# A change to a kernel

A Trainium2 kernel in raw Bass. Each change is traced through the code before it is run; then its result is given, and at the end why.

## The inputs

From the reference program:

~~~python
kernel_name = 'mk_gnn_ffn_d1_gnn_r8_481e9d'
~~~

The reference program's inputs, by name, type and shape:

~~~text
x: float32 [12500, 256]
src: int32 [200000]
dst: int32 [200000]
edge_weight: float32 [200000]
L0_gnn_W1: float32 [256, 256]
L0_gnn_b1: float32 [256]
L0_gnn_W2: float32 [256, 256]
L0_gnn_b2: float32 [256]
L0_ffn_W1: float32 [256, 1024]
L0_ffn_b1: float32 [1024]
L0_ffn_Wg: float32 [1024, 8]
L0_ffn_bg: float32 [8]
L0_ffn_Wd: float32 [8, 1024, 256]
L0_ffn_bd: float32 [8, 256]
~~~

## The kernel

This version passes the check below. Parts that the changes do not touch are left out, as marked.

~~~python
import concourse.bass as bass
from concourse import mybir
from contextlib import ExitStack
P = 128
def bass_gnn_then_routed_ffn(
    nc: bass.Bass,
    x: bass.AP,
    src: bass.AP,
    dst: bass.AP,
    edge_weight: bass.AP,
    gnn_W1: bass.AP,
    gnn_b1: bass.AP,
    gnn_W2: bass.AP,
    gnn_b2: bass.AP,
    ffn_W1: bass.AP,
    ffn_b1: bass.AP,
    ffn_Wg: bass.AP,
    ffn_bg: bass.AP,
    ffn_Wd: bass.AP,
    ffn_bd: bass.AP,
    out: bass.AP,
):
    f32, i32, i16 = mybir.dt.float32, mybir.dt.int32, mybir.dt.int16
    ALU, ACT, AX = mybir.AluOpType, mybir.ActivationFunctionType, mybir.AxisListType
    N, C = x.shape
    E = dst.shape[0]
    HID = ffn_W1.shape[1]
    NX = ffn_Wg.shape[1]
    KC = C // P
    KH = HID // P
    T = 4
    GE = T * P
    W = 96
    SLOTS = 8
    HALF = SLOTS // 2
    ITERS = -(-E // (GE * SLOTS))
    NG = ITERS * SLOTS
    NH = NG // HALF
    NB = -(-N // P)
# ... lines 40 to 46 stand in the diff
    HA = (NB - LATE) // 2
    CLEAR = AGG * 17 // 32
    GCH = -(-NG // P)
    AHEAD = 4
    TBL = NG + AHEAD * HALF
    FULL_ROWS = E // GE
    LAST_EDGES = E - FULL_ROWS * GE
    FIRST_GATHERS = [max(1, -(-(E - (NG - 1 - u) * GE) // P)) if E < (NG - u) * GE else T for u in range(HALF)]
    FEWER = [T - n for n in FIRST_GATHERS] + [0] * HALF
    BODY = (GCH - 1) * P
    TAILG = NG - BODY
    NT = NB + NX - 1
    QB = 4
    RING = 2 * QB
    LB = 7
    PAY = HID + C
    FAR = float(NT * P)
    PG = P + NX
    PERB = 512 // PG
    FUSED = 2 * PERB
    EPS = 1e-5
    PACK = 14
    KWIN = (N - 1) // W
    LNT = 7
    LNR = LNT * P
    LNC = NB // LNT
    RAWI = LNC // 2 + 1
    LNSHORT = LNC * LNR - N
    assert NH - 1 + LEAD >= NB and LATE + 2 * HA == NB
    assert SLOTS == 2 * HALF and HALF == 4 and NB < 256 and NPAD < (1 << PACK)
    assert NB % (2 * LB) == 0 and C + (KH - FUSED) * P <= 512 and 0 < TAILG <= 32 and FULL_ROWS > BODY
# ... lines 78 to 84 left out
    with ctx:
# ... lines 86 to 91 left out
        aggT = sb("aggT", [P, KC, AGG])
# ... lines 93 to 97 left out
        S = sb("S", [P, HALF, T, W])
# ... lines 99 to 103 left out
        wg1 = sb("wg1", [P, KC, C])
        wg2 = sb("wg2", [P, KC, C])
        w1 = sb("w1", [P, KC, HID])
        identg = sb("identg", [P, KH, PG])
        b1col = sb("b1col", [P, KH])
        brow = sb("brow", [P, 2 * C + NX])
        zb = sb("zb", [P, C])
        ident = sb("ident", [P, P])
        flip = sb("flip", [P, P])
        ones = sb("ones", [P, P])
        upto = sb("upto", [P, P])
        zeros = sb("zeros", [P, KC, P])
        stage = sb("stage", [P, KC, P])
# ... lines 117 to 119 left out
        HT = work[:, 0:HID].rearrange("p (k n) -> p k n", k=KH)
        hid = work[:, HID:2 * HID].rearrange("p (k n) -> p k n", k=KH)
        payh = work[:, 2 * HID:3 * HID]
        w0 = 3 * HID
        xnT = work[:, w0:w0 + C].rearrange("p (k n) -> p k n", k=KC)
        xn2, x1, xb = (work[:, w0 + C * n:w0 + C * (n + 1)] for n in (1, 2, 3))
# ... lines 126 to 128 left out
        bstat = sb("bstat", [P, 6])
        bmv = sb("bmv", [P, 2])
        bstd = sb("bstd", [P, 2])
        lgpart = sb("lgpart", [P, 2, NX])
        LG = sb("LG", [P, NB + DEPTH + 1, NX])
        lgflat = LG[:, :, :].rearrange("p b e -> p (b e)")
        lg0 = 0
        def of_logits(*shape):
# ... lines 137 to 141 left out
            assert lg0 <= (NB + DEPTH + 1) * NX
# ... lines 143 to 171 left out
        def gate(n):
            return rflat[:, n * NB * NX:(n + 1) * NB * NX].rearrange("p (b e) -> p b e", e=NX)
        def per_node(n):
            return rflat[:, 7 * NB * NX + n * NB:7 * NB * NX + (n + 1) * NB]
        wdk = flat[:, 0:NX * KH * C].rearrange("p (k xc) -> p k xc", k=KH)
        o1 = NX * KH * C
# ... lines 178 to 186 left out
        HTx = work[:, 0:2 * HID].rearrange("p (b k n) -> p b k n", b=2, k=KH)
        assert KC == 2 and max(o3 + QB * PAY, o4 + NRING * LB * NT) <= KC * AGG and 6 * RW + 8 * GCH <= KC * AGG
        assert 8 * GCH * P <= 16 * C and 7 * NB * NX + 16 * NB <= SLOTS * T * C
        pA = ps("pA", [P, 2, 512])
        pZ = ps("pZ", [P, 512])
        pT = ps("pT", [P, 512])
        pB = ps("pB", [P, 1024])
        pC = ps("pC", [P, 1024])
        pOV = pZ[:, C:C + KC * W]
# ... lines 196 to 199 left out
        pLG = pZ[:, C + KC * W:C + KC * W + NX]
        def group_sum(u):
            at = u % 2 * C
            return pA[:, u // 2, at:at + KC * W]
# ... lines 204 to 250 left out
        s_elu = [sem(f"elu_ready_{l}") for l in range(2)]
        s_free = [sem(f"elu_store_done_{l}") for l in range(2)]
# ... lines 253 to 255 left out
        s_xb = sem("x_block_loaded")
        s_tick = sem("dve_tick_step")
        s_var2 = sem("block_variance_ready")
        s_std2 = sem("block_std_ready")
        s_xn2 = sem("block_normalised")
        s_xT = sem("block_transposed")
        s_xTc = sem("block_transpose_copied")
        s_hT = sem("hidden_ready")
        s_hb = sem("hidden_biased")
        s_gelu = sem("hidden_activated")
        s_log = sem("logits_ready")
        s_lgp = sem("logits_parts_ready")
        s_lg = sem("logits_copied")
# ... lines 269 to 273 left out
        s_dlog = sem("logits_less_max_ready")
        s_gexp = sem("gate_exp_ready")
        s_oh = sem("choice_ready")
        s_rank = sem("ranks_ready")
# ... lines 278 to 309 left out
        class Steps:
            def __init__(self, eng, semaphore):
                self.eng, self.sem, self.base, self.n = eng, semaphore, 0, 0
            def then(self, ins, own=False):
                self.n += 1
                ins.then_inc(self.sem, 1)
                (hold if own else need)(self.eng, self.sem, self.base + self.n)
        def within(value, low, high):
            return nc.s_assert_within(value, low, high, skip_runtime_bounds_check_because=
                                      "windows end at the group's largest dst, which is below the number of nodes")
# ... lines 320 to 326 left out
        def flows(k, j):
            return not isinstance(j, int) or j - k < NB
# ... lines 329 to 341 left out
        def _(sp):
# ... lines 343 to 358 left out
            for to, frm in ((wg1, gnn_W1), (wg2, gnn_W2), (w1, ffn_W1),
                            (identg[:, :, P:PG], ffn_Wg)):
                sp.dma_start(to[:, :, :], frm.rearrange("(k p) n -> p k n", p=P)).then_inc(s_w, 16)
            for at, frm in ((0, gnn_b1), (C, gnn_b2), (2 * C, ffn_bg)):
                n = frm.shape[0]
                sp.dma_start(brow[:, at:at + n], frm.rearrange("(a n) -> a n", a=1).to_broadcast([P, n]))\
                  .then_inc(s_w, 16)
            with nc.allow_non_contiguous_dma(reason="1024 bias values, once"):
                sp.dma_start(b1col[:, :], ffn_b1.rearrange("(k p) -> p k", p=P)).then_inc(s_w, 16)
            sp.sem_inc(s_free[0], 1)
            sp.wait_ge(s_elu[0], 2)
            sp.sem_inc(s_free[0], 1)
            with sp.Fori(0, NB) as b:
                sp.wait_ge(s_elu[0], b + 3)
                sp.dma_start(h1_d[block_of(b), :], hout).then_inc(s_h1st, 16)
                sp.wait_ge(s_h1st, 16 * (b + 1))
                sp.sem_inc(s_free[0], 1)
            sp.sem_inc(s_free[1], 1)
            sp.sem_inc(s_payfree, 1)
            sp.wait_ge(s_elu[1], 1)
            def load_x(j):
                if isinstance(j, int) and j == 0:
                    sp.dma_start(xb[0:LAST, :], x[(NB - 1) * P:N, :]).then_inc(s_xb, 16)
                else:
                    sp.dma_start(xb, x[block_of(j), :]).then_inc(s_xb, 16)
            load_x(0)
            def blocks_io(j, load=None, x1_rows=True, hidden_rows=True):
                if x1_rows or load is not None:
                    sp.wait_ge(s_elu[1], j + 2)
                if load is not None:
                    load()
                if x1_rows:
                    sp.dma_start(pay_d[block_of(j - 1), HID:PAY], x1).then_inc(s_x1st, 16)
                    sp.wait_ge(s_x1st, 16 * j)
                sp.sem_inc(s_free[1], 1)
                sp.wait_ge(s_payc, j + 2)
                if hidden_rows:
                    sp.dma_start(pay_d[block_of(j - DEPTH), 0:HID], payh).then_inc(s_payst, 16)
                    sp.wait_ge(s_payst, 16 * (j - DEPTH + 1))
                sp.sem_inc(s_payfree, 1)
            for j in range(DEPTH):
                blocks_io(j, lambda: load_x(j), x1_rows=j > 0, hidden_rows=False)
            with sp.Fori(DEPTH, NB) as j:
                blocks_io(j, lambda: load_x(j))
            for j in range(NB, NB + DEPTH):
                blocks_io(j, x1_rows=j == NB)
            sp.wait_ge(s_stage[1], NB + 1)
            for k in range(KH):
                sp.dma_start(wdk[:, k, :].rearrange("p (x c) -> p x c", x=NX),
                             ffn_Wd[:, k * P:(k + 1) * P, :].rearrange("x p c -> p x c")).then_inc(s_wd, 16)
            sp.dma_start(bd, ffn_bd.rearrange("x (a c) -> a (x c)", a=1).to_broadcast([P, NX * C])).then_inc(s_wd, 16)
# ... lines 410 to 415 left out
        def _(pool):
# ... lines 417 to 419 left out
            pool.memset(ones[:, :], 1.0).then_inc(s_const, 1)
            pool.memset(zeros[:, :, :], 0.0).then_inc(s_const, 1)
            pool.wait_ge(s_const, 2)
            pool.affine_select(out=ident[:, :], in_=ones[:, :], compare_op=ALU.is_equal, fill=0.0, base=0,
                               pattern=[[-1, P]], channel_multiplier=1).then_inc(s_const, 1)
            pool.affine_select(out=flip[:, :], in_=ones[:, :], compare_op=ALU.is_equal, fill=0.0, base=-(P - 1),
# ... lines 426 to 499 left out
        def _(act):
            def copy_table(n):
# ... lines 502 to 505 left out
                act.activation((tsrc, twgt, tdst)[n // GCH][:, :, at:at + cnt],
                               pB[:, (n % 2) * 512:(n % 2 + 1) * 512].rearrange("p (t g) -> p t g", t=T)[:, :, 0:cnt],
                               ACT.Copy).then_inc(s_tcopied, 1)
            act.wait_ge(s_const, 2)
            act.activation(aggT[:, 1, CLEAR:], zeros[:, 0, 0:1].to_broadcast([P, AGG - CLEAR]), ACT.Copy)\
               .then_inc(s_aggclear, 1)
            for n in range(3 * GCH):
                copy_table(n)
            act.wait_ge(s_const, NCONST)
            act.wait_ge(s_grow, 1)
            act.wait_ge(s_tcopied, 3 * GCH)
            act.activation(aggT[:, 0, :], zeros[:, 0, 0:1].to_broadcast([P, AGG]), ACT.Copy).then_inc(s_aggclear, 1)
            def stage_block(layer, j, h):
                act.wait_ge(s_add[layer], HALF * h + HALF)
                hold(act, s_z[layer], j + 1)
                act.activation(stage[:, :, :], aggT[:, :, block_of(j)],
                               ACT.Copy).then_inc(s_stage[layer], 1)
            def exponent(layer, j):
                act.wait_ge(s_zb[layer], j + 2)
                act.wait_ge(s_elu[layer], j + 1)
                act.activation(zneg[:, :], zb[:, :], ACT.Relu, scale=-1.0).then_inc(s_zneg[layer], 1)
                act.wait_ge(s_zneg[layer], j + 1)
                act.activation(zexp[:, :], zneg[:, :], ACT.Exp, scale=-1.0).then_inc(s_zexp[layer], 1)
            def tick1(j, h):
                if flows(0, j):
                    stage_block(0, j, h)
                exponent(0, j)
                if flows(0, j):
                    hold(act, s_stage[0], j + 2)
                    act.activation(aggT[:, :, block_of(j)], zeros[:, :, :], ACT.Copy).then_inc(s_blkclear, 1)
            def tick2(j, h):
                if flows(0, j):
# ... lines 538 to 556 stand in the diff
                at = c * LNR - ((c + 3) >> 4) * LNSHORT - ((c + 2) >> 4) * LNR
                return bass.ds(at if isinstance(c, int) else nc.s_assert_within(
                    at, 0, N - LNR, skip_runtime_bounds_check_because="the last chunk ends at the last row"), LNR)
            def load_chunk(c, buf):
                act.dma_start(xc[buf], x[chunk_rows(c), :].rearrange("(p t) f -> p t f", t=LNT)).then_inc(s_xin, 16)
            def row_root(pair, s):
                act.wait_ge(s_var, pair + 1)
                act.activation(std[:, s:s + 2, :], mv[:, s:s + 2, :, 1], ACT.Sqrt, bias=epsc[:, :]).then_inc(s_std, 1)
            def row_normalise(pair, s):
                act.wait_ge(s_nmr, pair + 1)
                for n in range(2):
                    for t in range(T):
                        last = act.activation(rows[:, s + n, t, :], rows[:, s + n, t, :], ACT.Identity,
                                              bias=nmr[:, s + n, t:t + 1], scale=rstd[:, s + n, t:t + 1])
                    last.then_inc(s_na, 1)
            def chunk_root(c):
                act.wait_ge(s_xvar, c + 1)
                act.activation(xstd[:, :], xmv[:, :, 1], ACT.Sqrt, bias=epsc[:, :]).then_inc(s_xstd, 1)
            def chunk_normalise(c, buf):
                act.wait_ge(s_xnmr, c + 1)
                for t in range(LNT):
                    last = act.activation(xc[buf][:, t, :], xc[buf][:, t, :], ACT.Identity,
                                          bias=xnmr[:, t:t + 1], scale=xrstd[:, t:t + 1])
                last.then_inc(s_xna, 1)
            def chunk_store(c, buf):
                hold(act, s_xna, c + 1)
                act.dma_start(xn_d[chunk_rows(c), :].rearrange("(p t) f -> p t f", t=LNT), xc[buf])\
                   .then_inc(s_xst, 16)
            row_root(0, 0)
# ... lines 586 to 591 left out
            chunk_root(0)
            def raw_half(i, half, with_chunk):
                h = 2 * i + half
                ahead = (1 - half) * HALF
                if with_chunk:
                    hold(act, s_xst, 16 * h + 1)
                    load_chunk(h + 1, 1 - half)
                row_root(2 * h + 2, ahead)
                row_normalise(2 * h + 2, ahead)
                if with_chunk:
                    chunk_normalise(h, half)
                    chunk_store(h, half)
                    chunk_root(h + 1)
                row_root(2 * h + 3, ahead + 2)
                row_normalise(2 * h + 3, ahead + 2)
            with act.Fori(0, LNC // 2) as i:
                for half in range(2):
                    raw_half(i, half, True)
            for half in range(2):
                raw_half(RAWI - 1, half, False)
            act.wait_ge(s_xin, 16 * (LNC + 1))
            act.preload_act_table(ACT.Exp)
            for layer in range(2):
                with act.Fori(0 if layer else RAWI, ITERS) as i:
                    for half in range(2):
                        h = 2 * i + half
                        _, start, end = half_flags(act, layer, h)
                        ticks(act, start, end, lambda j: (tick1, tick2)[layer](j, h))
                _, start, end = half_flags(act, layer, NH)
# ... lines 621 to 632 stand in the diff
            for c in range(NB // LB):
                n = c % NRING
                need(act, s_lmm, c - NRING + 1)
                act.wait_ge(s_in, c + 1)
                for k in range(LB):
                    last = act.activation(tile_is[:, n, k, :], in_tile[n][:, k, :], ACT.Copy,
                                          scale=NUM[:, c * LB + k:c * LB + k + 1])
                last.then_inc(s_tile, 1)
            act.wait_ge(s_gT, 1)
            act.activation(stage[0:NB, 0, :], pG, ACT.Copy).then_inc(s_gTc, 1)
            def copy_half(t, b2):
                act.wait_ge(s_eT, t + 1)
                act.wait_ge(s_y, t + 1)
                act.activation(HTx[:, b2, 0:KH // 2, :],
                               (pB, pC)[b2][:, 0:512].rearrange("p (k n) -> p k n", k=KH // 2),
                               ACT.Copy).then_inc(s_eTa, 1)
            with act.Fori(0, NT // 2) as i:
                for b2 in range(2):
                    copy_half(2 * i + b2, b2)
            copy_half(NT - 1, 0)
        @block.vector
        def _(dve):
            v = nc.vector
            tc = Steps(dve, s_tchain)
            tc.then(v.memset(epsc[:, :], EPS))
            v.memset(aggT[:, 1, 0:CLEAR], 0.0).then_inc(s_aggclear, 1)
            def stage_idx(layer, h, at):
                to = idx[:, bass.ds(at, 1), :, :].rearrange("p a g t -> p (a g) t")
                v.tensor_copy(to, tsrc[:, :, bass.ds(h * HALF, HALF)].rearrange("p t g -> p g t"))\
# ... lines 662 to 696 left out
            v.tensor_copy(identg[:, :, 0:P], ident[:, :].unsqueeze(1).to_broadcast([P, KH, P])).then_inc(s_const, 1)
# ... lines 698 to 706 left out
            def overflow(layer, g, base):
                ws, we = overflow_windows(dve, g)
                with dve.If(ws < we):
                    with dve.Fori(ws, we) as w:
# ... lines 711 to 721 left out
                        v.tensor_tensor(far, far, pOV.rearrange("p (k n) -> p k n", k=KC), ALU.add)\
# ... lines 723 to 740 left out
            def add_group(layer, h, u, base):
# ... lines 742 to 744 left out
                v.tensor_tensor(to, to, group_sum(u).rearrange("p (k n) -> p k n", k=KC), ALU.add)\
# ... lines 746 to 749 left out
            def row_statistics(pair, s, value):
                for n in range(2):
                    dve.wait_ge(s_gath[0][s + n], value - 16 * FEWER[s + n])
                    for t in range(T):
                        last = v.bn_stats(stats[:, s + n, t, :], rows[:, s + n, t, :])
                last.then_inc(s_st, 1)
                hold(dve, s_st, pair + 1)
                for n in range(2):
                    for t in range(T):
                        last = v.bn_aggr(mv[:, s + n, t, :], stats[:, s + n, t, :])
                last.then_inc(s_var, 1)
            def row_scales(pair, s):
                dve.wait_ge(s_std, pair + 1)
                v.reciprocal(rstd[:, s:s + 2, :], std[:, s:s + 2, :]).then_inc(s_rstd, 1)
                dve.wait_ge(s_rstd, pair + 1)
                v.scalar_tensor_tensor(out=nmr[:, s:s + 2, :], in0=mv[:, s:s + 2, :, 0], scalar=-1.0,
                                       in1=rstd[:, s:s + 2, :], op0=ALU.mult, op1=ALU.mult).then_inc(s_nmr, 1)
            def chunk_statistics(c, buf):
                dve.wait_ge(s_xin, 16 * (c + 1))
                for t in range(LNT):
                    last = v.bn_stats(xstats[:, t, :], xc[buf][:, t, :])
                last.then_inc(s_xs, 1)
                hold(dve, s_xs, c + 1)
                for t in range(LNT):
                    last = v.bn_aggr(xmv[:, t, :], xstats[:, t, :])
                last.then_inc(s_xvar, 1)
            def chunk_scales(c):
                dve.wait_ge(s_xstd, c + 1)
                v.reciprocal(xrstd[:, :], xstd[:, :]).then_inc(s_xrstd, 1)
                dve.wait_ge(s_xrstd, c + 1)
                v.scalar_tensor_tensor(out=xnmr[:, :], in0=xmv[:, :, 0], scalar=-1.0, in1=xrstd[:, :],
                                       op0=ALU.mult, op1=ALU.mult).then_inc(s_xnmr, 1)
            def z_biased(layer, j):
# ... lines 783 to 788 stand in the diff
                dve.wait_ge(s_zneg[layer], j + 1)
                v.tensor_scalar(zb[:, :], zb[:, :], 0.0, None, ALU.max).then_inc(s_eln[layer], 1)
                if layer == 0:
                    dve.wait_ge(s_free[0], j + 1)
                dve.wait_ge(s_eln[layer], j + 1)
                dve.wait_ge(s_zexp[layer], j + 2)
                return v.scalar_tensor_tensor(out=to, in0=zexp[:, :], scalar=-1.0, in1=zb[:, :],
                                              op0=ALU.add, op1=ALU.add)
            def tick1(j):
                z_biased(0, j)
                elu(0, j, hout).then_inc(s_elu[0], 1)
            bc = Steps(dve, s_tick)
            def logits_before(j):
                dve.wait_ge(s_payc, j + 1)
                dve.wait_ge(s_log, j + 1)
                v.tensor_reduce(lgpart[:, 0, :], pF[:, :, :, P:PG].rearrange("p b c e -> p e b c"),
                                axis=AX.XY, op=ALU.add)
                v.tensor_tensor(lgpart[:, 1, :], pLG, brow[:, 2 * C:2 * C + NX], ALU.add).then_inc(s_lgp, 1)
# ... lines 807 to 843 stand in the diff
            dve.wait_ge(s_grow, 1)
            LOr, HIr, NVf, INC, STA = grow(1, i32), grow(0), grow(2), grow(3), grow(4)
            tc.then(v.tensor_copy(LOr[:, 0:NG], pROW[0]))
            tc.then(v.tensor_copy(NVf[:, 0:NG], pROW[1]))
            tc.then(v.tensor_scalar(HIr[:, 0:NG], NVf[:, 0:NG], float(W), float(W - 1), ALU.mult, ALU.add))
            tc.then(v.tensor_tensor(HIr[:, 0:NG], HIr[:, 0:NG], pROW[0], ALU.add))
            tc.then(v.tensor_scalar(HIr[:, 0:NG], HIr[:, 0:NG], float(N - 1), None, ALU.min))
            tc.then(v.tensor_tensor_scan(INC[:, 0:NG], NVf[:, 0:NG], NVf[:, 0:NG], 0.0, ALU.add, ALU.bypass))
            tc.then(v.tensor_tensor(STA[:, 0:NG], INC[:, 0:NG], NVf[:, 0:NG], ALU.subtract))
            for r, frm in ((0, STA), (1, INC)):
                tc.then(v.tensor_copy(wins[0:1, :, r], frm[:, 0:NG]))
            LO4 = LOr[:, 0:NG].rearrange("o (h g) -> o h g", g=HALF)
            for r in range(2):
                pair = regs[0:1, 0:NH, 1 + r]
                tc.then(v.tensor_scalar(pair, LO4[:, :, 2 * r + 1], PACK, None, ALU.logical_shift_left))
                tc.then(v.tensor_tensor(pair, pair, LO4[:, :, 2 * r], ALU.bitwise_or))
            A, B, R = grow(5), grow(6), grow(7, i32)
            FL = grow(2)
            FLX = (grow(1), grow(2))
            A1 = grow(7)
            tc.then(v.memset(work[0:1, 5 * GCH * P:7 * GCH * P], -float(P)))
            tc.then(v.tensor_reduce(A[:, 0:NH], HIr[:, 0:NG].rearrange("o (h g) -> o h g", g=HALF),
                                    axis=AX.X, op=ALU.max))
            d = 1
            while d <= NH:
                tc.then(v.tensor_tensor(B[:, 0:NH + 1], A[:, 0:NH + 1], A[:, d:d + NH + 1], ALU.max))
                A, B, d = B, A, 2 * d
            tc.then(v.tensor_copy(R[:, 0:NH], A[:, 1:NH + 1]))
            tc.then(v.tensor_scalar(R[:, 0:NH], R[:, 0:NH], 7, None, ALU.arith_shift_right))
            tc.then(v.tensor_copy(A[:, 0:NH], R[:, 0:NH]))
            tc.then(v.tensor_scalar(A[:, 0:NH], A[:, 0:NH], -1.0, float(NB - 1), ALU.mult, ALU.add))
            row_scales(0, 0)
            tc.then(v.tensor_scalar(B[:, 0:NH], tnum[0:1, 0:NH], float(LEAD), None, ALU.add))
            tc.then(v.tensor_tensor(A[:, 0:NH], A[:, 0:NH], B[:, 0:NH], ALU.min))
            tc.then(v.tensor_scalar(A1[:, 0:NH], tnum[0:1, 0:NH], 2.0, -4.0 * (RAWI - 1), ALU.mult, ALU.add))
# ... lines 879 to 885 left out
            for word, ends, to in ((0, A1, 3), (1, A, 0)):
                F = FLX[word]
                tc.then(v.tensor_tensor(F[:, 1:NH + 1], F[:, 1:NH + 1], ends[:, 0:NH], ALU.add))
                tc.then(v.scalar_tensor_tensor(out=F[:, 2:NH + 1], in0=ends[:, 0:NH - 1], scalar=256.0,
                                               in1=F[:, 2:NH + 1], op0=ALU.mult, op1=ALU.add))
# ... lines 891 to 894 left out
            v.memset(bmv[:, :], 1.0).then_inc(s_regs, 1)
            for sm in (s_zb[0], s_zb[1], s_xn2, s_hb, s_elu[0], s_elu[1], s_var2, s_xTc, s_lg):
# ... lines 897 to 900 left out
            for layer in range(2):
# ... lines 902 to 940 left out
                def add_half(i, half, later):
# ... lines 942 to 945 left out
                    ticks(dve, start, end, (tick1, tick2)[layer])
# ... lines 947 to 959 left out
                ticks(dve, start, end, (tick1, tick2)[layer])
# ... lines 961 to 963 left out
            DLg, EXg, SCg, OHg, CNTg, INCg, PLg = (gate(n) for n in range(7))
            MXg, EMg, SMg, RSg, GATEg, SMXg, VAL, ATg, FARV, PLACE, TIL, LAN, NUM = (per_node(n) for n in range(13))
            PLi, TLi = (per_node(n).bitcast(i32) for n in (13, 14))
            EARLY, LAST_ONES, ALL = slice(LATE, NB), slice(0, LATE), slice(0, NB)
            def wide(a, b):
                return a[:, b].unsqueeze(2).to_broadcast([P, b.stop - b.start, NX])
            def across(a, b):
                return a.unsqueeze(1).to_broadcast([P, b.stop - b.start, NX])
            def less_max(b):
                gc.then(v.tensor_reduce(MXg[:, b], LG[:, b, :], axis=AX.X, op=ALU.max))
                v.tensor_tensor(DLg[:, b, :], LG[:, b, :], wide(MXg, b), ALU.subtract).then_inc(s_dlog, 1)
            def largest(b):
                gc.then(v.tensor_reduce(EMg[:, b], EXg[:, b, :], axis=AX.X, op=ALU.max))
                gc.then(v.tensor_tensor(SCg[:, b, :], EXg[:, b, :], wide(EMg, b), ALU.is_equal))
            def preferred(b):
                gc.then(v.tensor_tensor(SCg[:, b, :], SCg[:, b, :], across(prefer[:, :], b), ALU.mult))
                gc.then(v.tensor_reduce(SMXg[:, b], SCg[:, b, :], axis=AX.X, op=ALU.max))
            def one_choice(b):
                gc.then(v.tensor_tensor(SCg[:, b, :], SCg[:, b, :], wide(SMXg, b), ALU.is_equal))
            def valid_choice(b):
                v.tensor_tensor(OHg[:, b, :], SCg[:, b, :], wide(VAL, b), ALU.mult).then_inc(s_oh, 1)
            def gate_sums(b):
                gc.then(v.tensor_reduce(SMg[:, b], EXg[:, b, :], axis=AX.X, op=ALU.add))
                gc.then(v.reciprocal(RSg[:, b], SMg[:, b]))
            def running(experts, b):
                for e in experts:
                    last = v.tensor_tensor_scan(INCg[:, b, e], CNTg[:, b, e], CNTg[:, b, e], 0.0, ALU.add, ALU.bypass)
                gc.then(last)
            def chosen_places(b):
                gc.then(v.tensor_tensor(PLg[:, b, :], PLg[:, b, :], OHg[:, b, :], ALU.mult))
# ... lines 994 to 1011 stand in the diff
                                     pA[:, n, 0:HA * NX].rearrange("p (b e) -> p b e", e=NX))
            last.then_inc(s_cnt, 1)
            dve.wait_ge(s_cnt, 1)
            running(range(0, 5), EARLY)
            logits_before(NB + DEPTH)
            dve.wait_ge(s_lg, NB + DEPTH + 2)
            less_max(LAST_ONES)
            running(range(5, NX), EARLY)
            dve.wait_ge(s_gexp, 2)
            largest(LAST_ONES)
            preferred(LAST_ONES)
            one_choice(LAST_ONES)
            valid_choice(LAST_ONES)
            dve.wait_ge(s_rank, 2)
            for n in range(2):
                b = slice(LATE + n * HA, LATE + (n + 1) * HA)
                last = v.tensor_tensor(PLg[:, b, :], INCg[:, b, :],
                                       pA[:, n, 0:HA * NX].rearrange("p (b e) -> p b e", e=NX), ALU.add)
            gc.then(last)
            chosen_places(EARLY)
            dve.wait_ge(s_rank, 3)
            late_counts, late_ranks = (p[:, 0:LATE * NX].rearrange("p (b e) -> p b e", e=NX) for p in (pC, pB))
            gc.then(v.tensor_copy(CNTg[:, 0:LATE, :], late_counts))
            gc.then(v.tensor_tensor(CNTg[:, 0, :], CNTg[:, 0, :], INCg[:, NB - 1, :], ALU.add))
            running(range(NX), LAST_ONES)
            n_e, tiles, ends, starts, first = (zexp[:, 8 * n:8 * n + NX] for n in range(5))
            ti, tj = (zexp[:, 8 * n:8 * n + NX].bitcast(i32) for n in (5, 6))
            assert NX == 8
            gc.then(v.tensor_scalar(n_e, INCg[:, LATE - 1, :], float(P - 1), None, ALU.add))
# ... lines 1041 to 1043 left out
            gc.then(v.tensor_tensor_scan(ends, tiles, tiles, 0.0, ALU.add, ALU.bypass))
            gc.then(v.tensor_tensor(starts, ends, tiles, ALU.subtract))
            gc.then(v.tensor_scalar(first, starts, float(P), None, ALU.mult))
            gc.then(v.tensor_tensor(PLg[:, 0:LATE, :], INCg[:, 0:LATE, :], late_ranks, ALU.add))
            chosen_places(LAST_ONES)
            gc.then(v.tensor_tensor(PLg, OHg, across(first, ALL), ALU.mult))
            gc.then(v.tensor_reduce(PLACE, PLg, axis=AX.X, op=ALU.add))
            gc.then(v.tensor_tensor(PLACE, PLACE, ATg, ALU.add))
            gc.then(v.tensor_tensor(PLACE, PLACE, FARV, ALU.add))
# ... lines 1053 to 1055 left out
            gc.then(v.scalar_tensor_tensor(out=LAN, in0=TIL, scalar=-float(P), in1=PLACE,
                                           op0=ALU.mult, op1=ALU.add))
            for c in range(NB // LB):
# ... lines 1059 to 1061 left out
                def blocks(a, width):
                    return a[:, c * LB:c * LB + LB].unsqueeze(2).to_broadcast([P, LB, width])
                v.tensor_tensor(in_tile[n], tnum[:, :].unsqueeze(1).to_broadcast([P, LB, NT]),
                                blocks(TIL, NT), ALU.is_equal).then_inc(s_in, 1)
                v.tensor_tensor(lane_is[:, n, :, :], iota_p[:, :].unsqueeze(1).to_broadcast([P, LB, P]),
                                blocks(LAN, P), ALU.is_equal).then_inc(s_lane, 1)
                if c == 1:
                    gate_sums(LAST_ONES)
# ... lines 1070 to 1072 left out
            et.then(v.tensor_scalar(lists[:, :], pL, float(N), None, ALU.add))
# ... lines 1074 to 1080 left out
            for e in range(1, NX):
                et.then(v.tensor_scalar(tmp, tnum[0:1, :], starts[:, e:e + 1], None, ALU.is_ge))
                et.then(v.tensor_tensor(ex, ex, tmp, ALU.add))
            v.tensor_scalar(etab[0:1, :], ex, float(C), None, ALU.mult).then_inc(s_etr, 1)
            dve.wait_ge(s_wd, 16 * (KH + 1))
            dve.wait_ge(s_etr, 1)
            def copy_half(t, b2):
                dve.wait_ge(s_eT, t + 1)
                v.tensor_copy(HTx[:, b2, KH // 2:KH, :],
                              (pB, pC)[b2][:, 512:1024].rearrange("p (k n) -> p k n", k=KH // 2)).then_inc(s_eTd, 1)
            def output(t, q, nth):
                ec = dve.value_load(etab[0:1, bass.ds(t, 1)], min_val=0, max_val=(NX - 1) * C)
                dve.wait_ge(s_y, t + 3)
                v.tensor_tensor(obuf[:, q, :], pA[:, q % 2, 0:C], bd[:, bass.ds(ec, C)], ALU.add).then_inc(s_yb, 1)
                dve.wait_ge(s_gg[q], 16 * nth)
                dve.wait_ge(s_yb, t + 1)
                v.scalar_tensor_tensor(out=obuf[:, q, :], in0=obuf[:, q, :], scalar=gates[:, q:q + 1],
                                       in1=payx[:, q, HID:PAY], op0=ALU.mult, op1=ALU.add).then_inc(s_o, 1)
# ... lines 1099 to 1110 left out
        def _(pe):
            mm = nc.tensor.matmul
# ... lines 1113 to 1115 left out
            def transposed(n, rowtable, c):
                cnt = P if c < GCH - 1 else TAILG
                need(pe, s_tcopied, n - 1)
                for t in range(T):
                    at = (n % 2) * 512 + t * P
                    last = nc.tensor.transpose(pB[:, at:at + cnt], rowtable[0:cnt, c, t * P:(t + 1) * P],
# ... lines 1122 to 1129 left out
            for c in range(GCH):
                pe.wait_ge(s_rel, c + 1)
                transposed(2 * GCH + c, rrel, c)
            pe.wait_ge(s_gvec, 1)
            for c in range(GCH):
                cnt = P if c < GCH - 1 else TAILG
                at = NG - c * P - cnt
                for to, vector in zip(pROW, (gvec(0), gvec(3))):
                    last = mm(to[:, at:at + cnt], vector[0:cnt, c:c + 1], flip[0:cnt, P - cnt:P],
                              start=True, stop=True)
            last.then_inc(s_grow, 1)
            pe.wait_ge(s_tcopied, 3 * GCH)
            pe.wait_ge(s_regs, 1)
            pe.wait_ge(s_const, NCONST)
            for sm in (s_xT, s_hT, s_z[0], s_z[1], s_log, s_hback):
                pe.sem_inc(sm, 1)
            pe.sem_inc(s_y, 2)
            def products(slot, Sx, to, semaphore):
                for k in range(KC):
                    for t in range(T):
                        last = mm(to[:, k * W:(k + 1) * W], rows[:, slot, t, k * P:(k + 1) * P], Sx[:, t, :],
                                  start=(t == 0), stop=(t == T - 1))
                last.then_inc(semaphore, 1)
            def z_part(layer, j):
                wg = (wg1, wg2)[layer]
                pe.wait_ge(s_stage[layer], j + 2)
                pe.wait_ge(s_zb[layer], j + 2)
                for k in range(KC):
                    last = mm(pZ[:, 0:C], stage[:, k, :], wg[:, k, :], start=(k == 0), stop=(k == KC - 1))
# ... lines 1159 to 1173 stand in the diff
                last.then_inc(s_hback, 1)
                if flows(1, j):
                    pe.wait_ge(s_zb[1], j + 2)
# ... lines 1177 to 1192 stand in the diff
                        last = nc.tensor.transpose(pT[:, k * P:(k + 1) * P], xn2[:, k * P:(k + 1) * P], ident[:, :])
                    last.then_inc(s_xT, 1)
            def rows_ready(layer, i, h, u, half, raw):
                if raw:
                    pe.wait_ge(s_na, HALF * h + u + 1)
                else:
                    pe.wait_ge(s_gath[layer][half * HALF + u], (i + 1) * (16 * T) - 16 * FEWER[half * HALF + u])
            def half_of(layer, i, half, raw, tick):
                h = 2 * i + half
                ovf, start, end = half_flags(pe, layer, h)
                with pe.If(ovf > 0):
                    for u in range(HALF):
                        ws, we = overflow_windows(pe, HALF * h + u)
                        with pe.If(ws < we):
                            with pe.Fori(ws, we) as w:
                                rows_ready(layer, i, h, u, half, raw)
                                pe.wait_ge(s_ovS[layer], w + 1)
                                products(half * HALF + u, Sov, pOV, s_ovmm[layer])
                            pe.wait_ge(s_ovadd[layer], we)
                for u in range(HALF):
                    g = HALF * h + u
                    rows_ready(layer, i, h, u, half, raw)
                    pe.wait_ge(s_S[layer], g + 1)
                    if u % 2 == 0:
                        pe.wait_ge(s_add[layer], g + 2)
                    products(half * HALF + u, S[:, u, :, :], group_sum(u), s_mm[layer])
                if not raw:
                    ticks(pe, start, end, tick)
            pe.wait_ge(s_w, 8 * 16)
            with pe.Fori(0, RAWI) as i:
                for half in range(2):
                    half_of(0, i, half, True, None)
            pe.wait_ge(s_na, HALF * (2 * RAWI + 1))
            for layer, tick in ((0, tick1), (1, tick2)):
                with pe.Fori(0 if layer else RAWI, ITERS) as i:
                    for half in range(2):
                        half_of(layer, i, half, False, tick)
                _, start, end = half_flags(pe, layer, NH)
                ticks(pe, start, end, tick)
            def early(what, n):
                b = slice(LATE + n * HA, LATE + (n + 1) * HA)
                return mm(pA[:, n, 0:HA * NX], what[:, :], gate(3)[:, b, :].rearrange("p b e -> p (b e)"),
                          start=True, stop=True)
            def late(to, what):
                return mm(to[:, 0:LATE * NX], what[:, :], gate(3)[:, 0:LATE, :].rearrange("p b e -> p (b e)"),
# ... lines 1238 to 1255 stand in the diff
            for c in range(NB // LB):
                n = c % NRING
                pe.wait_ge(s_tile, c + 1)
                pe.wait_ge(s_lane, c + 1)
                for k in range(LB):
                    last = mm(pL, lane_is[:, n, k, :], tile_is[:, n, k, :],
                              start=(c == 0 and k == 0), stop=(c == NB // LB - 1 and k == LB - 1))
                last.then_inc(s_lmm, 1)
            pe.wait_ge(s_gfin, 1)
            nc.tensor.transpose(pG, per_node(4), ident[:, :]).then_inc(s_gT, 1)
            pe.wait_ge(s_wd, 16 * (KH + 1))
            pe.wait_ge(s_etr, 1)
            def transpose_tile(i, q):
                pe.wait_ge(s_pg[q], 16 * (i + 1))
                for m in range(KH):
                    last = nc.tensor.transpose((pB, pC)[q % 2][:, m * P:(m + 1) * P],
                                               payx[:, q, m * P:(m + 1) * P], ident[:, :])
                last.then_inc(s_eT, 1)
            def expert(t, q):
                ec = pe.value_load(etab[0:1, bass.ds(t, 1)], min_val=0, max_val=(NX - 1) * C)
                pe.wait_ge(s_o, t + 1)
                pe.wait_ge(s_eTa, t + 1)
                pe.wait_ge(s_eTd, t + 1)
                for m in range(KH):
                    last = mm(pA[:, q % 2, 0:C], HTx[:, q % 2, m, :], wdk[:, m, bass.ds(ec, C)],
                              start=(m == 0), stop=(m == KH - 1))
                last.then_inc(s_y, 1)
            transpose_tile(0, 0)
            with pe.Fori(0, NT // QB) as i:
# ... lines 1285 to 1306 left out
~~~

## The check

Each version is built for the chip and then run in the instruction-level simulator with its race detector on. The run must end, and the outputs must be finite and agree with the reference within bounds. A version can fail by a data race, a semaphore race, a deadlock, NaN or inf, wrong values, a read of memory that it has not written, or a refusal by the build. The simulator fills memory that was never written with NaN and refuses most reads of bytes that still belong to an earlier tile.

## Change 1, to the kernel above

~~~diff
--- before.py
+++ after.py
@@ -40,7 +40,7 @@
     LAST = N - (NB - 1) * P
     NPAD = NB * P
     LEAD = 3
-    DEPTH = 5
+    DEPTH = 3
     AGG = NPAD + W
     LATE = DEPTH + 1
     NRING = 3
@@ -538,19 +538,20 @@
                     stage_block(1, j, h)
                 if flows(1, j):
                     exponent(1, j)
-                if flows(2, j):
-                    act.wait_ge(s_var2, j + 1)
+                act.wait_ge(s_hb, j + 2)
+                act.wait_ge(s_log, j + 1)
+                act.activation(HT, hid, ACT.Gelu).then_inc(s_gelu, 1)
+                if flows(1, j):
+                    act.wait_ge(s_var2, j + 2)
                     act.wait_ge(s_xn2, j + 1)
                     act.activation(bstd[:, 0:1], bmv[:, 1:2], ACT.Sqrt, bias=epsc[:, :]).then_inc(s_std2, 1)
+                if not flows(2, j):
+                    act.preload_act_table(ACT.Exp)
                 act.wait_ge(s_hback, j + 2)
                 act.wait_ge(s_payfree, j + 1)
                 act.activation(payh[:, 0:FUSED * P].rearrange("p (b c n) -> p b c n", b=2, n=P), pF[:, :, :, 0:P],
                                ACT.Copy)
                 act.activation(payh[:, FUSED * P:], pT[:, C:C + (KH - FUSED) * P], ACT.Copy).then_inc(s_payc, 1)
-                if flows(4, j):
-                    act.wait_ge(s_hb, j + 2)
-                    act.wait_ge(s_log, j + 2)
-                    act.activation(HT, hid, ACT.Gelu).then_inc(s_gelu, 1)
             for sm in (s_stage[0], s_zexp[0], s_stage[1], s_zexp[1], s_std2, s_gelu, s_payc):
                 act.sem_inc(sm, 1)
             def chunk_rows(c):
@@ -621,12 +622,11 @@
                 ticks(act, start, end, lambda j: (tick1, tick2)[layer](j, NH))
                 if layer == 0:
                     tick1(NB, None)
-            act.wait_ge(s_dlog, 1)
-            act.activation(gate(1)[:, LATE:, :], gate(0)[:, LATE:, :], ACT.Exp).then_inc(s_gexp, 1)
             for j in range(NB, NB + DEPTH):
                 tick2(j, None)
-                if j == NB + DEPTH - 2:
-                    act.preload_act_table(ACT.Exp)
+                if j == NB:
+                    act.wait_ge(s_dlog, 1)
+                    act.activation(gate(1)[:, LATE:, :], gate(0)[:, LATE:, :], ACT.Exp).then_inc(s_gexp, 1)
             act.wait_ge(s_dlog, 2)
             act.activation(gate(1)[:, 0:LATE, :], gate(0)[:, 0:LATE, :], ACT.Exp).then_inc(s_gexp, 1)
             NUM = per_node(12)
@@ -783,6 +783,8 @@
                 dve.wait_ge(s_z[layer], j + 1)
                 dve.wait_ge(s_zexp[layer], j + 1)
                 dve.wait_ge(s_elu[layer], j + 1)
+                if layer:
+                    dve.wait_ge(s_log, j + 1)
                 v.tensor_tensor(zb[:, :], pZ[:, 0:C], brow[:, layer * C:(layer + 1) * C], ALU.add)\
                  .then_inc(s_zb[layer], 1)
             def elu(layer, j, to):
@@ -807,37 +809,31 @@
                 dve.wait_ge(s_lgp, j + 1)
                 v.tensor_tensor(LG[:, bass.ds(j * -1 + (NB + DEPTH), 1), :].rearrange("p b e -> p (b e)"), lgpart[:, 0, :],
                                 lgpart[:, 1, :], ALU.add).then_inc(s_lg, 1)
-            def tick2(j, between=None):
+            def tick2(j):
                 bc.base, bc.n = 3 * j, 0
                 if flows(1, j):
                     z_biased(1, j)
                 logits_before(j)
-                if between:
-                    between()
-                if flows(3, j):
+                dve.wait_ge(s_hT, j + 1)
+                dve.wait_ge(s_gelu, j + 1)
+                v.tensor_tensor(hid, pB[:, :].rearrange("p (k n) -> p k n", k=KH),
+                                b1col[:, :].unsqueeze(2).to_broadcast([P, KH, P]), ALU.add).then_inc(s_hb, 1)
+                if flows(2, j):
                     dve.wait_ge(s_xT, j + 1)
-                    dve.wait_ge(s_hT, j + 1)
                     v.tensor_copy(xnT, pT[:, 0:C].rearrange("p (k n) -> p k n", k=KC)).then_inc(s_xTc, 1)
-                if flows(4, j):
-                    dve.wait_ge(s_hT, j + 1)
-                    dve.wait_ge(s_gelu, j + 1)
-                    v.tensor_tensor(hid, pB[:, :].rearrange("p (k n) -> p k n", k=KH),
-                                    b1col[:, :].unsqueeze(2).to_broadcast([P, KH, P]), ALU.add).then_inc(s_hb, 1)
                 if flows(1, j):
                     bc.then(elu(1, j, zb[:, :]))
-                if flows(2, j):
+                    dve.wait_ge(s_xb, 16 * (j + 1))
+                    dve.wait_ge(s_free[1], j + 1)
+                    dve.wait_ge(s_xn2, j + 1)
+                    v.tensor_tensor(x1, zb[:, :], xb, ALU.add).then_inc(s_elu[1], 1)
+                    dve.wait_ge(s_elu[1], j + 2)
+                    bc.then(v.bn_stats(bstat[:, :], x1), own=True)
+                    v.bn_aggr(bmv[:, :], bstat[:, :]).then_inc(s_var2, 1)
                     dve.wait_ge(s_std2, j + 2)
                     bc.then(v.reciprocal(bstd[:, 1:2], bstd[:, 0:1]))
                     dve.wait_ge(s_xT, j + 1)
                     v.tensor_scalar(xn2, x1, bmv[:, 0:1], bstd[:, 1:2], ALU.subtract, ALU.mult).then_inc(s_xn2, 1)
-                if flows(1, j):
-                    dve.wait_ge(s_xb, 16 * (j + 1))
-                    dve.wait_ge(s_free[1], j + 1)
-                    dve.wait_ge(s_xn2, j + 2)
-                    v.tensor_tensor(x1, zb[:, :], xb, ALU.add).then_inc(s_elu[1], 1)
-                    dve.wait_ge(s_elu[1], j + 2)
-                    bc.then(v.bn_stats(bstat[:, :], x1), own=True)
-                    v.bn_aggr(bmv[:, :], bstat[:, :]).then_inc(s_var2, 1)
             for u in range(HALF):
                 build_S(0, u, u)
             row_statistics(0, 0, 16 * T)
@@ -994,18 +990,19 @@
                 gc.then(v.tensor_reduce(ATg[:, b], PLg[:, b, :], axis=AX.X, op=ALU.add))
             dve.wait_ge(s_lg, NB + 1)
             dve.wait_ge(s_mm[1], NG + SLOTS)
+            tick2(NB)
             less_max(EARLY)
             gc.then(v.tensor_scalar(VAL, node[:, :], float(N), None, ALU.is_lt))
             gc.then(v.tensor_scalar(FARV, VAL, -FAR, FAR, ALU.mult, ALU.add))
             gc.then(v.tensor_scalar(NUM, node[:, :], -float(N), None, ALU.add))
-            tick2(NB)
+            tick2(NB + 1)
             dve.wait_ge(s_gexp, 1)
-            tick2(NB + 1, lambda: largest(EARLY))
+            largest(EARLY)
             preferred(EARLY)
-            tick2(NB + 2, lambda: one_choice(EARLY))
+            tick2(NB + 2)
+            one_choice(EARLY)
             valid_choice(EARLY)
-            tick2(NB + 3, lambda: gate_sums(EARLY))
-            tick2(NB + 4)
+            gate_sums(EARLY)
             dve.wait_ge(s_rank, 1)
             for n in range(2):
                 last = v.tensor_copy(CNTg[:, LATE + n * HA:LATE + (n + 1) * HA, :],
@@ -1159,15 +1156,27 @@
                 last.then_inc(s_z[layer], 1)
             def tick1(j):
                 z_part(0, j)
+            def hidden(part):
+                for m in part:
+                    for k in range(KC):
+                        last = mm(pB[:, m * P:(m + 1) * P], w1[:, k, m * P:(m + 1) * P], xnT[:, k, :],
+                                  start=(k == 0), stop=(k == KC - 1))
+                return last
             def tick2(j):
-                if flows(4, j - 1):
-                    pe.wait_ge(s_gelu, j + 1)
+                if flows(0, j):
+                    z_part(1, j)
+                split = KH // 2 if flows(1, j) else KH
+                if flows(2, j):
+                    pe.wait_ge(s_xTc, j + 2)
+                    pe.wait_ge(s_hb, j + 2)
+                    last = hidden(range(split))
+                    if split == KH:
+                        last.then_inc(s_hT, 1)
+                pe.wait_ge(s_gelu, j + 2)
                 pe.wait_ge(s_payc, j + 1)
                 pe.wait_ge(s_lg, j + 2)
                 for m in range(FUSED):
                     mm(pF[:, m // PERB, m % PERB, :], HT[:, m, :], identg[:, m, :], start=True, stop=True)
-                if flows(3, j):
-                    pe.wait_ge(s_xTc, j + 2)
                 for m in range(FUSED, KH):
                     at = C + (m - FUSED) * P
                     last = nc.tensor.transpose(pT[:, at:at + P], HT[:, m, :], ident[:, :])
@@ -1177,16 +1186,9 @@
                 for m in range(FUSED, KH):
                     last = mm(pLG, HT[:, m, :], identg[:, m, P:PG], start=(m == FUSED), stop=(m == KH - 1))
                 last.then_inc(s_log, 1)
-                if flows(3, j):
-                    pe.wait_ge(s_hb, j + 2)
-                    for m in range(KH):
-                        for k in range(KC):
-                            last = mm(pB[:, m * P:(m + 1) * P], w1[:, k, m * P:(m + 1) * P], xnT[:, k, :],
-                                      start=(k == 0), stop=(k == KC - 1))
-                    last.then_inc(s_hT, 1)
-                if flows(0, j):
-                    z_part(1, j)
-                if flows(2, j):
+                if flows(2, j) and split < KH:
+                    hidden(range(split, KH)).then_inc(s_hT, 1)
+                if flows(1, j):
                     pe.wait_ge(s_xn2, j + 2)
                     pe.wait_ge(s_payc, j + 2)
                     for k in range(KC):
@@ -1238,18 +1240,17 @@
                           start=True, stop=True)
             for j in range(NB, NB + DEPTH):
                 tick2(j)
-                if j == NB + DEPTH - 2:
-                    pe.wait_ge(s_oh, 1)
-                    for n in range(2):
-                        last = early(ones, n)
-                    last.then_inc(s_rank, 1)
+            pe.wait_ge(s_oh, 1)
+            for n in range(2):
+                last = early(ones, n)
+            last.then_inc(s_rank, 1)
             pe.wait_ge(s_cnt, 1)
             for n in range(2):
                 last = early(upto, n)
             last.then_inc(s_rank, 1)
             pe.wait_ge(s_oh, 2)
             pe.wait_ge(s_payc, NB + DEPTH + 1)
-            pe.wait_ge(s_hb, NB + 5)
+            pe.wait_ge(s_hb, NB + DEPTH + 1)
             late(pB, upto)
             late(pC, ones).then_inc(s_rank, 1)
             pe.wait_ge(s_xTc, NB + 3)
~~~

### Trace

1. Hunks in order.
- `DEPTH` 5→3: `LATE` = 4, `HA`, `LG` rows, SP's loop bounds, tail tick counts.
- ACT `tick2`: Gelu moves first and is unguarded, `s_log` wait j+2→j+1; Sqrt under `flows(1)` with `s_var2` ≥ j+2; new preload. Touches `HT`, `hid`, `bstd`.
- ACT tail: early Exp moves behind `tick2(NB)`.
- DVE `z_biased`: new `s_log` ≥ j+1 wait before reading `pZ`.
- DVE `tick2`: `hid` add unguarded and ahead of the `xnT` copy; x1, statistics and `xn2` in one tick. Touches `pB`, `pT`, `zb`, `bstat`, `bmv`, `s_tick`.
- DVE tail: three ticks, `less_max(EARLY)` after `tick2(NB)`.
- PE `tick2`: `z_part` first, `hidden` split in halves; banks `pZ`, `pB`, `pT`, `pF`.
- PE tail: `early(ones)` after all ticks, `s_hb` ≥ NB+4.

2. Counting. The semaphores in the printed preset loops start at 1, so tick j's increment yields j+2 and "≥ j+1" names tick j−1. In the tail (j an int), `flows(0)` is false from NB, `flows(1)` holds for NB only, `flows(2)` for NB and NB+1. The asserts: `LATE + 2*HA == NB` needs NB−LATE even; 6→4 keeps the parity.

3. Is the pipeline really three deep? Block b is staged and multiplied (`z_part`) in tick b. DVE tick b+1 makes x1, statistics, `xn2`; PE tick b+1 transposes it. DVE tick b+2 copies `xnT`; PE tick b+2 waits `s_xTc` ≥ j+2 and runs `hidden`. DVE tick b+3 biases, ACT tick b+3 applies Gelu, PE tick b+3 multiplies, ACT copies `payh`. SP stores `block_of(j - DEPTH)` after `s_payc` ≥ j+2: tick 3 stores block 0, tick NB+2 stores block NB−1. `logits_before(j)` takes tick j−1, block j−4, to row NB+3−j: j=4 gives row NB−1, j=NB+3 gives row 0, j=0 gives row NB+3, the last of `NB + DEPTH + 1` rows. Indices agree.

4. Can a steady tick deadlock? DVE `z_biased(j)` needs `s_z`, `s_zexp`, `s_log` of tick j−1; `logits_before` needs `s_payc`, `s_log` of j−1; the `hid` add needs `s_hT`, `s_gelu` of j−1; the copy needs `s_xT` of j−1. ACT: stage, exponent (`s_zb` j+2), Gelu (`s_hb` j+2). PE: `z_part` (stage, `s_zb`), half of `hidden` (`s_xTc`, `s_hb`), fused products (`s_gelu`, `s_lg` j+2). DVE then elu (`s_zexp` j+2), x1, statistics; ACT Sqrt; DVE `xn2` (`s_std2` j+2); ACT `payh` (`s_hback` j+2); PE transposes (`s_xn2`, `s_payc` j+2). PE reaches `s_hback` without anything from DVE's second half, so no cycle forms. SP raises `s_free[1]` to j+1 after `s_elu[1]` ≥ j+1, which tick j−1 gave.

5. Tail counts. `s_hT`: ticks 0..NB+1, final NB+3; DVE tick NB+2 asks NB+3. `s_hb`: ticks 0..NB+2, final NB+4, equal to `NB + DEPTH + 1`. `s_xTc` final NB+3, equal to the unchanged `pe.wait_ge(s_xTc, NB + 3)`. `s_xT` final NB+2; DVE tick NB+1 asks NB+2. `s_payc` and `s_log` final NB+4, as `logits_before(NB+3)` asks. `s_lg` ends at NB+5 = `NB + DEPTH + 2`. `s_tick`: three `bc.then` per tick through NB, base 3j holds. All are met.

6. Does `less_max(EARLY)` read finished rows? Rows 4..NB−1; row 4 = NB+3−j comes from j = NB−1, whose increment yields NB+1, and `dve.wait_ge(s_lg, NB + 1)` precedes. Rows 3..0 come from j = NB..NB+3, the `LAST_ONES`. ACT waits `s_dlog` 1 after its tick NB; DVE raises it after its own tick NB, which needs only ACT's tick NB. DVE waits `s_gexp` 1 after tick NB+1, which needs `s_gelu` of tick NB only.

7. Bank `pZ`, one bank holding z, `pOV`, `pLG`. Per the Trainium skill, "PSUM — Partial Sum Buffer", two engines in one bank and quadrant collide even at different columns. PE tick j writes z first, then `pLG`. DVE reads z in `z_biased(j+1)` behind `s_log` ≥ j+2, after both writes. PE's z write waits `s_zb` ≥ j+2, the completion of DVE's z read. Is DVE's `pLG` read in `logits_before(j)` ordered against that z write? `z_part` waits only `s_stage[1]` and `s_zb[1]` ≥ j+2. `s_zb` rises at `z_biased(j)`, which stands before `logits_before(j)` on DVE. So PE may start `mm(pZ[:, 0:C], ...)` while DVE executes `v.tensor_tensor(lgpart[:, 1, :], pLG, ...)`.

8. Did the old order close it? Yes: old PE `tick2` waited `s_lg` ≥ j+2 at its head, and `z_part(1, j)` came near the end. In the new order `z_part` precedes `pe.wait_ge(s_lg, j + 2)`. Does `s_stage` close it? `stage_block(1, j, h)` waits `s_add` ≥ HALF*h+HALF and holds on `s_z` j+1. In `add_half` the placement of the adds relative to `ticks` is left out; a wait on an add of the same half that followed the tick's end could not be met before the tick, since DVE's tick j needs ACT's `exponent(j)`, which follows `stage_block(j)`. Hence the stage signal precedes DVE's completion of tick j and carries nothing about `logits_before(j)`. Tick 0: `s_stage` 2, `s_zb` 2, and DVE's `pLG` read waits only `s_payc` 1, `s_log` 1. `pLG` is columns C+KC*W = 448..455 of the same 512-column bank as z at 0..255. A PE write and a DVE read of that bank are unordered in every tick 0..NB−1. The added `s_log` wait covers the other pairing, the z read against the `pLG` write, and leaves this one open.

9. `pB`: PE's `hidden` waits `s_hb` j+2 (DVE's read done); the DVE read waits `s_hT` j+1, raised on the last matmul, and matmuls complete in program order per the Trainium skill, "TensorE: Matmul & The Clock Gate". `xnT` overwrite lost its explicit `s_hT` wait, but the `hid` add just ahead waits the same value.

10. `pT`: DVE copy of 0:C raises `s_xTc` j+2, awaited before the HT transposes in ticks with `flows(2)`; tick NB+2 has no copy. ACT's read follows `s_hback` j+2, and the `xn2` transposes wait `s_payc` j+2. Ordered.

11. SBUF: Gelu overwrites `HT` after `s_log` j+1, the last HT reader of tick j−1. `x1` waits `s_free[1]` and `s_xn2` j+1. `bmv` is rewritten after Sqrt j−1, seen through `s_std2`. Tick 0's `hid` add reads `pB`, written earlier by the table transposes; whether all columns are written depends on omitted lines, and the old tick 0 made the same read under the same waits (`s_hT` 1, `s_gelu` 1).

12. Weighing. Counts, indices and tails close. One fault remains: `z_part(1, j)` writing bank `pZ` with no order against the `pLG` read in `logits_before(j)`, from the first tick of layer 1. The bytes are disjoint, so values are affected only through the bank conflict; the forecast is a data race by PSUM bank conflict.

Verdict before the run: it fails with a data race (chance of passing: 22 in 100).

### Result

The version failed with a data race.

~~~text
PsumBankConflict: PSUM bank conflict (core 0): PE WRITE(pZ) and the earlier DVE READ(pZ) both use PSUM bank 2, partitions 0-31, and nothing orders them: the earlier instruction is DVE instruction #3322 and engine PE is only synchronized with DVE instructions through #3320.
Prior Instruction I-12862 : DVE TensorTensor out=[dt.float32@lgpart_set+8:[[16, 128], [1, 8]]] in=[dt.float32@pZ_set+448:[[512, 128], [1, 8]], dt.float32@brow_set+512:[[520, 128], [1, 8]]] op=AluOpType.add  update:S[logits_parts_ready]++1
Current Instruction I-17120 :  PE Matmult wait:S[Z_biased_1]>=R[PE_tmp_17116] out=[dt.float32@pZ_set:[[512, 128], [1, 256]]] in=[dt.float32@wg2_set:[[512, 128], [1, 256]], dt.float32@stage_set:[[256, 128], [1, 128]]] start_tensor_calc=True stop_tensor_calc=False tile_size=(128, 128) tile_position=(0, 0) 
~~~

## Trying a fix

Steps 7 and 8 found this: DVE #3322 is the `pLG` read (`pZ_set+448`) in `logits_before(j)`, and the Matmult in `z_part(1, j)` waits only for `Z_biased_1`, leaving PE synchronized through #3320. PE must wait for `s_lg` at j+2 before z, as the old tick did.

~~~diff
--- before.py
+++ after.py
@@ -1164,4 +1164,5 @@
                 return last
             def tick2(j):
+                pe.wait_ge(s_lg, j + 2)
                 if flows(0, j):
                     z_part(1, j)
@@ -1175,5 +1176,4 @@
                 pe.wait_ge(s_gelu, j + 2)
                 pe.wait_ge(s_payc, j + 1)
-                pe.wait_ge(s_lg, j + 2)
                 for m in range(FUSED):
                     mm(pF[:, m // PERB, m % PERB, :], HT[:, m, :], identg[:, m, :], start=True, stop=True)
~~~

`s_lg` reaches j+2 only after DVE has waited for `s_lgp`, so the `pLG` read is complete before PE writes z; the later `pF` products stay behind the same wait. The risk is a deadlock from waiting earlier. `logits_before(j)` needs only `s_payc` and `s_log` of tick j-1, and the `z_biased(1, j)` ahead of it needs only tick j-1 signals, so no cycle forms. A further conflict hidden in omitted lines is the remaining doubt. Chance of passing: 86 in 100.

The patched version passed the check.

The run confirms that the patched version ends without a race in the simulator; it was not run on a chip. The patch cures the fault. The cause says `z_part` "waits only for `Z_biased_1`"; it also waits for `s_stage[layer]` at j+2, which does not order this read. Given up is the overlap of z with `logits_before(j)`; a wait for `s_lgp` at j+1 ahead of `z_part` would give up slightly less.

## Why change 1 failed

The rule that decides the case comes from the Trainium skill, "PSUM — Partial Sum Buffer": two engines in one bank and quadrant collide even at disjoint columns. Before the change, `pe.wait_ge(s_lg, j + 2)` stood ahead of every matmul of PE's `tick2`, z included.

By that page, an overlap on a chip raises `PSUM_COLLISION` and the colliding reader mostly gets wrong data, here logits (not run).

The trace in hindsight. Steps 7 and 8 decided it.

Step 6 says DVE's tick NB+1 "needs `s_gelu` of tick NB only". It also waits for `s_payc`, `s_log`, `s_xT` and `s_hT` at NB+2; the conclusion stands. The same step says DVE's tick NB "needs only ACT's tick NB"; it also waits for PE's tick NB−1 (`s_z`, `s_log`, `s_hT`, `s_xT` at NB+1) and for SP (`s_xb`, `s_free[1]`). Step 1 says Gelu "moves first" in ACT's `tick2`; it moves ahead of Sqrt but stays behind `stage_block` and `exponent`, as step 4 has it.

Step 2 took DVE's preset of 1 from a loop whose body is left out. Step 8 argued about `s_stage` around left-out lines of `add_half`; the message settles that it does not order the pair. "Every tick 0..NB−1" is not shown by the message, which reports one pair. The patched version keeps tick 0's `pB` read of step 11, and the simulator accepts it.

To carry over. When a matmul is moved earlier in a TensorE tick, list the waits it has jumped over and check each against every other engine's access to the same PSUM bank and quadrants, including accesses at other columns under another name.
